# A change to a kernel

A Trainium2 kernel in Tile for eight cores. Each change is traced through the code before it is run; then its result is given, and at the end why.

## The inputs

From the reference program:

~~~python
kernel_name = 'mk_sandwich_d1_jaxref_r4_d56d23'
~~~

The reference program's inputs, by name, type and shape, before any split over the cores:

~~~text
L0_attn_x: bfloat16 [4, 1024, 512]
L0_attn_Wq: bfloat16 [512, 512]
L0_attn_Wk: bfloat16 [512, 128]
L0_attn_Wv: bfloat16 [512, 128]
L0_attn_Wo: bfloat16 [512, 512]
L0_ffn_gate_w: bfloat16 [64, 512]
L0_ffn_gate_up_proj: bfloat16 [64, 512, 384]
L0_ffn_down_proj: bfloat16 [64, 192, 512]
L0_ffn_shared_gate_w: bfloat16 [384, 512]
L0_ffn_shared_up_w: bfloat16 [384, 512]
L0_ffn_shared_down_w: bfloat16 [512, 384]
~~~

## The kernel

This version passes the check below. Parts that the changes do not touch are left out, as marked.

~~~python
import numpy as np
import concourse.bass as bass
import concourse.tile as tile
from concourse import mybir
from concourse.kernels.custom_comms.mesh import tile_mesh_allgather_device, tile_mesh_alltoall_device
G = [list(range(8))]
W8 = ("core_a", "core_b", "hbm")
BF = mybir.dt.bfloat16
F32 = mybir.dt.float32
I32 = mybir.dt.int32
U32 = mybir.dt.uint32
ALU = mybir.AluOpType
ACTF = mybir.ActivationFunctionType
AX = mybir.AxisListType
NB, S, D, E, CAP, I_, SI = 4, 1024, 512, 64, 128, 192, 384
T = NB * S
# ... lines 17 to 27 left out
def _tables():
# ... lines 29 to 31 left out
    fr = np.outer(np.arange(S, dtype=np.float32), inv)
    c, s = np.cos(fr), np.sin(fr)
    rope = np.zeros((128, S), np.float32)
    for h in range(4):
        for d in range(16):
            rope[32 * h + d] = c[:, d // 2]
            rope[32 * h + 16 + d] = (-1.0 if d % 2 == 0 else 1.0) * s[:, d // 2]
# ... lines 39 to 63 left out
    return rope.astype(bf), big, small
def kernel(tc: tile.TileContext, ins: dict, outs: list) -> None:
# ... lines 66 to 83 left out
    ):
        xs = cp.tile([128, NB, D], BF, name="xs")
# ... lines 86 to 92 left out
        for b in range(1, NB):
            nc.sync.dma_start(out=xs[:, b, :], in_=xv[:, b, :])
        ident, tri, rep = big[:, 0:128], big[:, 128:256], big[0:32, 256:384]
        hsel = big[:, 384:388]
        neg = big[:, 388:516]
        selb = big[:, 516:516 + 1024].rearrange("p (b s) -> p b s", b=8)
        diag = big[:, 1540:1540 + 64]
        iota16 = big[:, 1604:1620]
        lt8 = big[:, 1620:1684].rearrange("p (e f) -> p e f", e=8)
        iota1 = big[:, 1684:1812]
        wks = cp.tile([128, 4, 16], BF, name="wks")
        nc.scalar.dma_start(out=wks[:], in_=wk[:, :].rearrange("(k p) c -> p k c", p=128))
        wb = cp.tile([128, 4, 48], BF, name="wb")
        nc.scalar.dma_start(out=wb[:, :, 32:48], in_=wv[:, :].rearrange("(k p) c -> p k c", p=128))
        rope = cp.tile([128, S], BF, name="rope")
        nc.scalar.dma_start(out=rope[:], in_=rope_d[:, :])
        ropk = cp.tile([48, S], BF, name="ropk")
        nc.scalar.dma_start(out=ropk[0:32, :], in_=rope_d[0:32, :])
        mhalf = cp.tile([128, 4], F32, name="mhalf")
        nc.gpsimd.memset(mhalf[:], -0.5)
        nc.vector.memset(ropk[32:48, :], 1.0)
        wa = cp.tile([128, 4, 4, 32], BF, name="wa")
        wqv = wqs[:].rearrange("p k (h d) -> p (k h) d", h=4)
        wav = wa[:].rearrange("p k h d -> p (k h) d")
        nc.gpsimd.tensor_copy(wav[:, :, 0:16], wqv)
        nc.gpsimd.tensor_copy(wav[:, :, 16:32:2], wqv[:, :, 1:16:2])
        nc.gpsimd.tensor_copy(wav[:, :, 17:32:2], wqv[:, :, 0:16:2])
        nc.gpsimd.tensor_copy(wb[:, :, 0:16], wks[:])
        nc.gpsimd.tensor_copy(wb[:, :, 16:32:2], wks[:, :, 1:16:2])
        nc.gpsimd.tensor_copy(wb[:, :, 17:32:2], wks[:, :, 0:16:2])
        xtab = dp.tile([T + 128, D], BF, name="xtab")
# ... lines 124 to 147 stand in the diff
                nc.tensor.transpose(ps[:, k, :], src[:, 128 * k:128 * k + 128], ident)
            o = wp.tile([128, 4, 128], BF, name=name, bufs=bufs)
            nc.vector.tensor_copy(o[:], ps[:])
            return o
        state = [dict() for _ in range(NB)]
        mv0 = cp.tile([128, NB, 2], F32, name="mv0")
        r0 = cp.tile([128, NB], F32, name="r0")
        ve0 = cp.tile([128, NB], F32, name="ve0")
        xTs = []
        for grp in ((0,), (1, 2, 3)):
            lo, hi = grp[0], grp[-1] + 1
            for b in grp:
                st6 = wp.tile([128, 6], F32, name="st6")
                nc.vector.bn_stats(st6[:], xs[:, b, :])
                nc.vector.bn_aggr(mv0[:, b, :], st6[:])
            nc.vector.tensor_scalar(ve0[:, lo:hi], mv0[:, lo:hi, 1], EPS, None, ALU.add)
            nc.gpsimd.tensor_tensor(r0[:, lo:hi], ve0[:, lo:hi], mhalf[:, lo:hi], ALU.pow)
            for b in grp:
                xn = wp.tile([128, D], BF, name="xn")
                nc.vector.tensor_scalar(xn[:], xs[:, b, :], mv0[:, b, 0:1], r0[:, b:b + 1], ALU.subtract, ALU.mult)
                xTs.append(transpose4(xn, "xT", bufs=4))
        for b in range(NB):
            xall = wp.tile([128, 8, 512], BF, name="xall", tag="b8", bufs=4)
            tile_mesh_allgather_device(tc, xall[:], xTs[b][:].rearrange("p k t -> p (k t)"),
                                       "R p f -> S p R f", replica_groups=G)
            state[b]["xall"] = xall
        xl = state[3]["xall"]
        small = cp.tile([128, 40], F32, name="small")
        wos = cp.tile([128, 4, D], BF, name="wos")
        gws = cp.tile([64, D], BF, name="gws")
        sgs = [pp.tile([128, D], BF, name=f"sg{c}", tag="xg", bufs=10) for c in range(3)]
        sus = [pp.tile([128, D], BF, name=f"su{c}", tag="xg", bufs=10) for c in range(3)]
        sds = [pp.tile([128, SI], BF, name=f"sd{c}", tag="xg", bufs=10) for c in range(4)]
        gus = cp.tile([128, 8, 4, SI], BF, name="gus")
        dns = cp.tile([96, 8, 2, D], BF, name="dns")
        zer = cp.tile([128, 1, D], BF, name="zer")
# ... lines 184 to 187 left out
        for b in range(NB):
# ... lines 189 to 191 left out
            vps.append(vp)
        sentinel = dp.tile([128, 2], BF, name="sentinel")
        hold = nc.sync.dma_start(out=sentinel[:, :], in_=xl[:, 7, 0:2])
        with tc.issue_after(hold.ins):
# ... lines 196 to 200 left out
            for c in range(3):
                nc.sync.dma_start(out=sgs[c][:], in_=sg[128 * c:128 * c + 128, :])
                nc.sync.dma_start(out=sus[c][:], in_=su[128 * c:128 * c + 128, :])
# ... lines 204 to 207 left out
                    nc.sync.dma_start(out=gus[:, e, k], in_=gup[e, 128 * k:128 * k + 128, :])
                for k in range(2):
                    nc.sync.dma_start(out=dns[:, e, k], in_=dwn[e, 96 * k:96 * k + 96, :])
            nc.sync.dma_start(out=xtab[T:T + 128, :], in_=zer[:, 0, :])
            for i in range(12):
                nc.sync.dma_start(out=ptab[256 * i:256 * (i + 1), :].rearrange("(k p) d -> p k d", p=128),
                                  in_=zer[:].to_broadcast([128, 2, D]))
            nc.sync.dma_start(out=ptab[T:T + 128, :], in_=zer[:, 0, :])
        sgT = cp.tile([128, 4, SI], BF, name="sgT")
        suT = cp.tile([128, 4, SI], BF, name="suT")
        sdT = cp.tile([128, 3, D], BF, name="sdT")
        gwT = cp.tile([128, 4, E], BF, name="gwT")
        def wT_gate():
            ps = misc([128, 4, 64], BF)
            for k in range(4):
                nc.tensor.transpose(ps[:, k, :], gws[:, 128 * k:128 * k + 128], ident[0:64, 0:64])
            nc.vector.tensor_copy(gwT[:], ps[:])
        def wT_up(src, dst, k):
            ps = misc([128, 3, 128], BF)
            for c in range(3):
                nc.tensor.transpose(ps[:, c, :], src[c][:, 128 * k:128 * k + 128], ident)
            nc.vector.tensor_copy(dst[:, k, :], ps[:].rearrange("p c t -> p (c t)"))
        def wT_down(k):
            ps = misc([128, 4, 128], BF)
            for c in range(4):
                nc.tensor.transpose(ps[:, c, :], sds[c][:, 128 * k:128 * k + 128], ident)
            nc.vector.tensor_copy(sdT[:, k, :], ps[:].rearrange("p c t -> p (c t)"))
        def qkv_units(b):
            st = state[b]
            st["qp"] = wp.tile([128, S], BF, name="qp")
# ... lines 238 to 259 stand in the diff
                nc.tensor.matmul(pk[:], rep, st["kb"][0:32, sl], start=True, stop=True)
                nc.vector.tensor_scalar(st["kp"][:, sl], pk[:], 1.0, 0.0, ALU.mult, ALU.max,
                                        accum_out=st["km"][:, n:n + 1])
            def vrow(n):
                pv = misc([128, 4, 16], F32)
                for j in range(4):
                    jj = 4 * n + j
                    nc.tensor.matmul(pv[:, j, :], st["kb"][32:48, 128 * jj:128 * jj + 128], ident[32:48, 32:48],
                                     start=True, stop=True)
                nc.vector.tensor_copy(vps[b][:, 4 * n:4 * n + 4, 0:16], pv[:])
            def bound():
                qp, kp, km = st["qp"], st["kp"], st["km"]
                ex = wp.tile([128, 5], F32, name="exb")
                nc.vector.tensor_scalar(qp[:], qp[:], 1.0, 0.0, ALU.mult, ALU.max, accum_out=ex[:, 0:1])
                nc.vector.tensor_scalar(qp[:], qp[:], 1.0, 0.0, ALU.mult, ALU.min, accum_out=ex[:, 1:2])
                nc.vector.tensor_scalar(kp[:], kp[:], 1.0, 0.0, ALU.mult, ALU.min, accum_out=ex[:, 2:3])
                nc.vector.scalar_tensor_tensor(ex[:, 3:4], ex[:, 1:2], -1.0, ex[:, 0:1], ALU.mult, ALU.max)
                nc.vector.tensor_tensor(km[:, 0:1], km[:, 0:1], km[:, 1:2], ALU.max)
                nc.vector.scalar_tensor_tensor(ex[:, 4:5], ex[:, 2:3], -1.0, km[:, 0:1], ALU.mult, ALU.max)
                bd = wp.tile([128, 1], BF, name="bd")
                nc.vector.tensor_tensor(bd[:], ex[:, 3:4], ex[:, 4:5], ALU.mult)
                st["bd"] = bd
            def flag():
                pf = misc([1, 4], F32)
                nc.tensor.matmul(pf[:], st["bd"][:], hsel, start=True, stop=True)
                fx = wp.tile([1, 1], F32, name="fx")
                nc.vector.tensor_reduce(fx[:], pf[:], AX.X, ALU.max)
# ... lines 287 to 295 stand in the diff
                js = [0, 1, 2, 3] if J == 0 else [4, 0, 5, 1, 6, 2, 7, 3]
                for n, j in enumerate(js):
                    steps.append((b, J, j, n == 0, n == len(js) - 1))
        accs = {}
        def s_exp(b, J, j, first, last):
            st = state[b]
            qp, kp = st["qp"], st["kp"]
            qo = 128 * max(0, j - 4 * J)
            pts = []
            for hp in range(2):
                sp = psS.tile([128, 2, 512], F32, name="sp", tag="sp")
                for hh in range(2):
                    h = 2 * hp + hh
                    hs = slice(32 * h, 32 * h + 32)
                    nc.tensor.matmul(sp[:, hh, qo:512], kp[hs, 128 * j:128 * j + 128],
                                     qp[hs, 512 * J + qo:512 * J + 512], start=True, stop=(j < 4 * J),
                                     skip_group_check=True)
                if j >= 4 * J:
                    for hh in range(2):
                        nc.tensor.matmul(sp[:, hh, qo:qo + 128], ident, neg, start=False, stop=True,
                                         skip_group_check=True)
                pt = pp.tile([128, 2, 512], BF, name="pt", bufs=5)
                nc.scalar.activation(pt[:, :, qo:512], sp[:, :, qo:512], ACTF.Exp, scale=0.25)
                pts.append(pt)
            return pts, qo
        def pv_step(b, J, j, first, last, pts, qo):
            if first:
                accs[(b, J)] = psA.tile([128, 512], F32, name="acc", tag="acc")
            acc = accs[(b, J)]
            for h in range(4):
# ... lines 326 to 331 left out
        def exact_attention(b):
            st = state[b]
            qp, kp, on = st["qp"], st["kp"], st["on"]
            fl = nc.values_load(st["fl"][0:1, 0:1], min_val=0, max_val=1)
            with tc.If(fl > 0):
                sc = wp.tile([128, 2, 1024], F32, name="sc", tag="b8", bufs=4)
                pb = wp.tile([128, 4, 1024], BF, name="pb", tag="b8", bufs=4)
                ssb, kcol = sc[:, 0], sc[:, 1]
                prob, pT, bias = pb[:, 0], pb[:, 1].rearrange("p (j q) -> p j q", j=8), pb[:, 2]
# ... lines 341 to 343 left out
                with tc.For_i(0, 8) as i:
                    nc.vector.tensor_scalar(bias, kcol, qi[:], -1.0e30, ALU.is_gt, ALU.mult)
                    for h in range(4):
                        qh = pb[:, 3, 128 * h:128 * h + 128]
                        nc.vector.tensor_scalar(qh, qp[:, bass.ds(i * 128, 128)], hsel[:, h:h + 1], None, ALU.mult)
# ... lines 349 to 351 left out
                        nc.vector.tensor_tensor(ssb, sp[:].rearrange("p n c -> p (n c)"), bias, ALU.add)
# ... lines 353 to 361 left out
                        for j in range(8):
                            nc.tensor.matmul(po[:], pT[:, j, :], vps[b][:, j, :], start=(j == 0), stop=(j == 7))
                        rx = wp.tile([128, 1], F32, name="rx", bufs=1)
                        nc.vector.reciprocal(rx[:], po[:, 16:17])
                        nc.vector.tensor_scalar(on[:, bass.ds(i, 1), h, :], po[:, 0:16].unsqueeze(1), rx[:], None, ALU.mult)
                    nc.vector.tensor_scalar(qi[:], qi[:], 128.0, None, ALU.add)
        def norm_out(b, J):
            st = state[b]
            if "on" not in st:
                st["on"] = wp.tile([128, 8, 4, 16], BF, name="on")
            on, asb = st["on"], st["asb"]
            ps = misc([128, 4, 4, 32], F32)
            for i in range(4):
                nc.tensor.matmul(ps[:, i].rearrange("p h d -> p (h d)"), asb[:, 128 * i:128 * i + 128], ident,
                                 start=True, stop=True)
            rc = wp.tile([128, 4, 4, 1], F32, name="rc")
            nc.vector.reciprocal(rc[:], ps[:, :, :, 16:17])
            nc.vector.tensor_tensor(on[:, 4 * J:4 * J + 4], ps[:, :, :, 0:16],
                                    rc[:].to_broadcast([128, 4, 4, 16]), ALU.mult)
            if J == 1:
                exact_attention(b)
                of = wp.tile([128, 8, 64], BF, name="of")
                tile_mesh_alltoall_device(tc, of[:], on[:].rearrange("p i h d -> p i (h d)"), replica_groups=G)
                st["of"] = of
        mws = cp.tile([128, NB, 8, 16], BF, name="mws")
        def post_units(b):
            st = state[b]
            def u1():
                st["oT"] = transpose4(st["of"][:].rearrange("p r f -> p (r f)"), "oT")
            def u2():
# ... lines 392 to 404 stand in the diff
            def u4():
                xn2 = wp.tile([128, D], BF, name="xn2")
                nc.vector.tensor_scalar(xn2[:], st["z"][:], st["mv2"][:, 0:1], st["r2"][:], ALU.subtract, ALU.mult)
                st["xn2"] = xn2
                if b == NB - 1:
                    st["xa"] = wp.tile([128, 8, D], BF, name="xa", tag="b8", bufs=4)
                    dst = st["xa"][:]
                else:
                    dst = xtab[S * b:S * b + S, :].rearrange("(r p) f -> p r f", p=128)
                tile_mesh_allgather_device(tc, dst, xn2[:], "R p f -> S p R f", replica_groups=G,
                                           stream="last" if b == NB - 1 else None)
            def u4b():
                st["x2T"] = transpose4(st["xn2"], "xT", bufs=4)
            def u5():
                pg = misc([128, E], F32)
                for k in range(4):
                    nc.tensor.matmul(pg[:], st["x2T"][:, k, :], gwT[:, k, :], start=(k == 0), stop=(k == 3))
                lg = wp.tile([128, E + 2], F32, name="lg")
                nc.vector.memset(lg[:, E:E + 2], -3.0e38)
                nc.vector.tensor_copy(lg[:, 0:E], pg[:])
                m8 = wp.tile([128, 8], F32, name="m8")
                nc.vector.max(m8[:], lg[:, 0:E])
                nm = wp.tile([128, 1], F32, name="nm")
                nc.vector.tensor_scalar(nm[:], m8[:, 0:1], -1.0, None, ALU.mult)
                nc.vector.memset(m8[:, 6:8], -3.0e38)
                lr = wp.tile([128, E + 2], F32, name="lr")
                nc.vector.match_replace(lr[:], m8[:], lg[:], 3.0e38)
                mw = wp.tile([128, 8, 16], BF, name="mw")
                lrv = lr[:, 0:E].rearrange("p (r e) -> p r e", r=8)
                nc.vector.tensor_scalar(mw[:, :, 0:8], lrv, 1.0e38, None, ALU.is_ge)
# ... lines 435 to 438 left out
            def u6():
# ... lines 440 to 445 left out
            return [(0, .22, .33, u1), (1.2, .85, .75, u2), (1.5, 0, 1.35, u3), (1.5, 0, .46, u4), (1.2, .22, .33, u4b), (1.2, .15, .75, u5), (1.5, 0, .3, u6)]
        def shared_units(b):
            st = state[b]
            def s1():
                st["pgt"] = misc([128, 3, 128], F32)
                for c in range(3):
                    for k in range(4):
                        nc.tensor.matmul(st["pgt"][:, c, :], sgT[:, k, 128 * c:128 * c + 128], st["x2T"][:, k, :],
# ... lines 454 to 457 left out
            def s2():
                put = misc([128, 3, 128], F32)
                for c in range(3):
                    for k in range(4):
                        nc.tensor.matmul(put[:, c, :], suT[:, k, 128 * c:128 * c + 128], st["x2T"][:, k, :],
                                         start=(k == 0), stop=(k == 3))
                tg = wp.tile([128, 3, 128], F32, name="tg", bufs=1)
                nc.vector.scalar_tensor_tensor(tg[:], st["th"][:], 1.0, st["pgt"][:], ALU.add, ALU.mult)
# ... lines 466 to 470 left out
        def route_units(b, tail):
# ... lines 472 to 474 left out
            def r1():
                C = misc([128, 8, 8], F32)
# ... lines 477 to 486 left out
                nc.vector.tensor_scalar(pos[:], pos[:], 1, None, ALU.subtract)
# ... lines 488 to 494 left out
                if b + 1 < NB:
                    with nc.allow_low_precision("counts up to 32 are exact in bf16"):
                        ms = wp.tile([128, 8], BF, name="ms")
                        nc.vector.tensor_reduce(ms[:], M[:, :, 0:8].rearrange("p t e -> p e t"), AX.X, ALU.add)
                        if b:
                            nc.vector.tensor_tensor(ms[:], ms[:], msum[0][:], ALU.add)
# ... lines 501 to 507 left out
            def r2():
# ... lines 509 to 520 left out
            return [(4.5, .3, .8, r1), (1, 0, 1.1, r2a), (.5, 0, .8, r2)]
        def slots(b0, nb):
            Gp = misc([128, 3, 64], F32)
            n = 0
            for b in range(b0, b0 + nb):
                HIt = state[b]["HI"][:].rearrange("p (t e) a -> p t (e a)", t=8)
                LV = state[b]["LV"]
                for t in range(8):
                    nc.tensor.matmul(Gp[:], HIt[:, t, :], LV[:, t].rearrange("p v e b -> p v (e b)"),
                                     start=(n == 0), stop=(n == 8 * nb - 1))
                    n += 1
            gm = wp.tile([128, 3, 64], BF, name="gm")
            nc.vector.tensor_tensor(gm[:], Gp[:], diag.unsqueeze(1).to_broadcast([128, 3, 64]), ALU.mult)
            R = misc([128, 3, 8], F32)
            gmv = gm[:].rearrange("p v (e b) -> p b v e", b=8)
            for bb in range(8):
                nc.tensor.matmul(R[:], selb[:, bb, :], gmv[:, bb], start=(bb == 0), stop=(bb == 7))
            rs = wp.tile([128, 3, 8], F32, name="rsb")
            nc.vector.tensor_copy(rs[:], R[:])
            inv = wp.tile([128, 8], F32, name="inv")
            nc.vector.tensor_scalar(inv[:], rs[:, 0], 0.5, small[:, 1:2], ALU.is_lt, ALU.mult)
            ia = wp.tile([128, 8], F32, name="ia")
            nc.vector.scalar_tensor_tensor(ia[:], rs[:, 0], 128.0, rs[:, 1], ALU.mult, ALU.add)
            idx = wp.tile([128, 8], U32, name="idx")
            nc.vector.scalar_tensor_tensor(idx[:], ia[:], -128.0, inv[:], ALU.add, ALU.add)
            wsl = wp.tile([128, 8], F32, name="wsl")
            nc.vector.tensor_scalar(wsl[:], rs[:, 2], 0.5, None, ALU.mult)
            return idx, wsl, rs
        def gathers(idx):
            xgs = []
            for e in range(8):
                xg = pp.tile([128, D], BF, name="xg", tag="xg", bufs=10)
                nc.gpsimd.indirect_dma_start(xg[:], None, xtab[:, :], bass.IndirectOffsetOnAxis(ap=idx[:, e:e + 1], axis=0))
                xgs.append(xg)
            return xgs
        def expert_pieces(n, trans, xT, wsl, outs, wid):
            gu, hd = {}, {}
            def up(e, half):
                if half == 0:
                    gu[e] = psS.tile([96, 4, 128], F32, name="gu", tag="sp")
                for c in (2 * half, 2 * half + 1):
# ... lines 562 to 564 left out
                if half == 0:
# ... lines 566 to 568 left out
            def hidden(e):
                tg = wp.tile([96, 2, 128], F32, name="etg")
                nc.vector.scalar_tensor_tensor(tg[:], hd[e][:], 1.0, gu[e][:, 0:2, :], ALU.add, ALU.mult)
# ... lines 572 to 574 left out
            def down(e):
# ... lines 576 to 578 left out
                if e % 2 == 0:
                    outs.append(pp.tile([128, 2, 512], BF, name="eo", tag="pt", bufs=5))
                nc.scalar.activation(outs[-1][:, e % 2, :], po[:], ACTF.Copy, scale=wsl[:, e:e + 1])
            pieces = [lambda: trans(0)] if trans else []
            for e in range(n):
                if trans and e < n - 1:
                    pieces.append(lambda e=e: trans(e + 1))
                pieces.append(lambda e=e: up(e, 0))
                pieces.append(lambda e=e: up(e, 1))
                if e:
                    pieces.append(lambda e=e: (down(e - 1), hidden(e)))
                else:
                    pieces.append(lambda e=e: hidden(e))
            pieces.append(lambda: down(n - 1))
            return pieces
        ae = {}
        def active_experts():
            ms = msum[0]
            c1 = misc([128, 8], F32)
            nc.tensor.matmul(c1[:], ones[:], ms[:], start=True, stop=True)
            act = wp.tile([128, 8], F32, name="act", bufs=1)
            nc.vector.tensor_scalar(act[:], c1[:], CAP - 0.5, None, ALU.is_lt)
            t64 = wp.tile([128, 8, 8], F32, name="t64", bufs=1)
            nc.vector.tensor_tensor(t64[:], lt8, act[:].unsqueeze(1).to_broadcast([128, 8, 8]), ALU.mult)
            rk = wp.tile([128, 8], F32, name="rk", bufs=1)
            nc.vector.tensor_reduce(rk[:], t64[:], AX.X, ALU.add)
            nc.vector.scalar_tensor_tensor(rk[:], act[:], -100.0, rk[:], ALU.mult, ALU.add)
            ia = wp.tile([128, 8], F32, name="iam", bufs=1)
            nc.vector.tensor_scalar(ia[:], iota16[:, 0:8], 100.0, None, ALU.subtract)
            P = cp.tile([128, 8, 8], BF, name="P")
            nc.vector.tensor_tensor(P[:], rk[:].unsqueeze(1).to_broadcast([128, 8, 8]),
                                    ia[:].unsqueeze(2).to_broadcast([128, 8, 8]), ALU.is_equal)
            ids = cp.tile([128, 9], I32, name="ids")
            with nc.allow_low_precision("one-hot sums of small integers"):
                nc.vector.tensor_tensor(t64[:], P[:], iota16[:, 0:8].unsqueeze(1).to_broadcast([128, 8, 8]), ALU.mult)
                nc.vector.tensor_reduce(ids[:, 0:8], t64[:], AX.X, ALU.add)
                nc.vector.tensor_reduce(ids[:, 8:9], act[:], AX.X, ALU.add)
                nc.vector.tensor_tensor(t64[:], P[:], ms[:].unsqueeze(1).to_broadcast([128, 8, 8]), ALU.mult)
                msr = cp.tile([128, 8], BF, name="msr")
                nc.vector.tensor_reduce(msr[:], t64[:], AX.X, ALU.add)
            ae["P"], ae["ids"], ae["msr"] = P, ids, msr
        def first_slots():
            ae["sl1"] = slots(0, 3)
        def first_gathers():
            ae["xg1"] = gathers(ae["sl1"][0])
        def positions(g):
            M = mws[:, NB - 1]
            gs = slice(4 * g, 4 * g + 4)
            tm = wp.tile([128, 16, 4, 8], BF, name="tm", bufs=1)
            nc.vector.tensor_tensor(tm[:], M.rearrange("p t (v e) -> p (t v) e", v=2).unsqueeze(2).to_broadcast([128, 16, 4, 8]),
                                    ae["P"][:, gs, :].unsqueeze(1).to_broadcast([128, 16, 4, 8]), ALU.mult)
            mr = wp.tile([128, 8, 2, 4], BF, name="mr2", bufs=1)
            with nc.allow_low_precision("one-hot selection is exact"):
                nc.vector.tensor_reduce(mr[:].rearrange("p t v a -> p (t v) a"), tm[:], AX.X, ALU.add)
            C = misc([128, 8, 4], F32)
            nc.tensor.matmul(C[:], ones[:], ae["msr"][:, gs].unsqueeze(1).to_broadcast([128, 8, 4]),
                             start=True, stop=False, skip_group_check=True)
            nc.tensor.matmul(C[:], tri, mr[:, :, 0, :], start=False, stop=False, skip_group_check=True)
            for t in range(7):
                nc.tensor.matmul(C[:, t + 1:8, :], ones[:], mr[:, t:t + 1, 0, :].to_broadcast([128, 7 - t, 4]),
                                 start=False, stop=(t == 6), skip_group_check=True)
# ... lines 640 to 647 stand in the diff
            oh = []
            for t in range(8):
                if t % 2 == 0:
                    o2 = wp.tile([128, 2, 4, 128], BF, name=f"oh{t}", tag=("qp", "kp")[t // 4])
                o = o2[:, t % 2]
                for a in range(4):
                    nc.vector.tensor_scalar(o[:, a, :], iota1, pos[:, t, a:a + 1], None, ALU.is_equal)
                oh.append(o)
                for k in range(4):
                    nc.tensor.matmul(gp[k // 2][:, k % 2, :], xa[:, t, 128 * k:128 * k + 128],
                                     o.rearrange("p a s -> p (a s)"), start=(t == 0), stop=(t == 7))
            xk = []
            for k in range(4):
                xt = pp.tile([128, 512], BF, name=f"xk{k}", tag="xg", bufs=10)
                if k % 2:
                    nc.scalar.copy(xt[:], gp[k // 2][:, k % 2, :])
                else:
                    nc.vector.tensor_copy(xt[:], gp[k // 2][:, k % 2, :])
                xk.append(xt)
            ws = misc([128, 4], F32)
            for a in range(4):
                for t in range(8):
                    nc.tensor.matmul(ws[:, a:a + 1], oh[t][:, a, :], mr[:, t, 1, a:a + 1], start=(t == 0), stop=(t == 7))
            wsl = wp.tile([128, 4], F32, name="wsl2", bufs=1)
            nc.vector.tensor_scalar(wsl[:], ws[:], 0.5, None, ALU.mult)
            dt = {}
            def disp(a):
                ps = misc([128, 8, 128], BF)
                for t in range(8):
# ... lines 677 to 685 stand in the diff
            for n, pc in enumerate(pieces):
                pc()
                if n % 3 == 0 and len(dt) < 4:
                    disp(len(dt))
            for t2 in range(4):
                sp = psS.tile([128, 2, 512], F32, name="cmb", tag="sp")
                for h in range(2):
                    for a in range(4):
                        nc.tensor.matmul(sp[:, h, :], dt[a][:, 2 * t2 + h, :], eo[a // 2][:, a % 2, :],
                                         start=(a == 0), stop=(a == 3))
                if g == 0:
                    nc.vector.tensor_copy(part[:, 2 * t2, :], sp[:, 0, :])
                    nc.scalar.copy(part[:, 2 * t2 + 1, :], sp[:, 1, :])
                else:
                    nc.vector.tensor_tensor(part[:, 2 * t2:2 * t2 + 2, :], part[:, 2 * t2:2 * t2 + 2, :], sp[:], ALU.add)
        def scatter(idx, outs, e):
            nc.gpsimd.indirect_dma_start(ptab[:, :], bass.IndirectOffsetOnAxis(ap=idx[:, e:e + 1], axis=0),
                                         outs[e // 2][:, e % 2, :], None, compute_op=ALU.add)
        def collect(b, src):
            pr = wp.tile([128, 8, D], BF, name="pr", tag="b8", bufs=4)
            tile_mesh_alltoall_device(tc, pr[:], src, replica_groups=G, stream=(None, "f1", "f2", "last")[b])
            state[b]["pr"] = pr
        def final(b):
            st = state[b]
            pr = st["pr"]
            ps = misc([128, 512], F32)
            for k in range(3):
# ... lines 713 to 719 stand in the diff
            nc.vector.scalar_tensor_tensor(cc[:], mv[:, 0:1], rr[:], st["mr"][:], ALU.mult, ALU.add)
            yo = wp.tile([128, D], BF, name="yo")
            nc.vector.tensor_scalar(yo[:], y[:], cc[:], None, ALU.subtract)
            ya = wp.tile([128, 8, D], BF, name="ya", tag="b8", bufs=4)
            tile_mesh_allgather_device(tc, ya[:], yo[:], "R p f -> S p R f", replica_groups=G,
                                       stream=(None, "f1", "f2", "last")[b])
            nc.sync.dma_start(out=out[b], in_=ya[:])
        class Chain:
            def __init__(self, units, start=0.0):
# ... lines 729 to 735 stand in the diff
                    dve -= d
                    if ch.u:
                        ch.ready = now + ch.u[0][0]
                        if ch.u[0][0] > 0 and ch not in force:
# ... lines 740 to 756 stand in the diff
            for i, stp in enumerate(steps):
                b, J, j, first, last = stp
                k = i % 12
                if k == 0 and b:
                    run_chains([qch], now, 0, 0, force=[qch])
# ... lines 762 to 774 stand in the diff
                if norm:
                    norm_out(*norm)
                    pe, dve = pe - .25, dve - 1.0
                norm = prev[0][:2] if prev is not None and prev[0][4] else None
                now += 1.3 * dur[k]
                prev = cur
            pv_step(*prev[0], *prev[1])
# ... lines 782 to 789 stand in the diff
            def halves(b):
                s1, s2 = (u[3] for u in shared_units(b))
# ... lines 792 to 833 stand in the diff
~~~

## The check

Each version is built for the chip and then run in the instruction-level simulator with its race detector on. The run must end, and the outputs must be finite and agree with the reference within bounds. A version can fail by a data race, a semaphore race, a deadlock, NaN or inf, wrong values, a read of memory that it has not written, or a refusal by the build. The simulator fills memory that was never written with NaN and refuses most reads of bytes that still belong to an earlier tile. Tile gives a tile its slot at its first write; tiles of one tag take their slots in the order in which the code first writes them, while other ready work may be reordered; a deadlock over slots is found when the kernel is built.

## Change 1, to the kernel above

~~~diff
--- before.py
+++ after.py
@@ -124,24 +124,27 @@
         ptab = dp.tile([T + 128, D], BF, name="ptab")
         def misc(shape, dt):
             return psM.tile(shape, dt, name="m", tag="m")
-        def rstd(var, n, name):
-            r = wp.tile([128, n], F32, name=name)
-            ve = wp.tile([128, n], F32, name=name + "e")
-            q = wp.tile([128, n], F32, name=name + "q")
+        def rstd(var, name, pool):
+            r = wp.tile([128, 1], F32, name=name)
+            ve = wp.tile([128, 1], F32, name=name + "e")
             nc.vector.tensor_scalar(ve[:], var, EPS, None, ALU.add)
+            if pool:
+                nc.gpsimd.tensor_tensor(r[:], ve[:], mhalf[:, 0:1], ALU.pow)
+                return r
+            q = wp.tile([128, 1], F32, name=name + "q")
             nc.vector.tensor_scalar(q[:].bitcast(I32), ve[:].bitcast(I32), 1, None, ALU.arith_shift_right)
             nc.vector.tensor_scalar(r[:].bitcast(I32), q[:].bitcast(I32), -1, 0x5F3759DF, ALU.mult, ALU.add)
-            for _ in range(3):
-                nc.vector.tensor_tensor(q[:], r[:], r[:], ALU.mult)
-                nc.vector.scalar_tensor_tensor(q[:], q[:], -0.5, ve[:], ALU.mult, ALU.mult)
-                nc.vector.scalar_tensor_tensor(r[:], q[:], 1.5, r[:], ALU.add, ALU.mult)
+            for c in (3.0, 12.0, 768.0):
+                nc.vector.tensor_scalar(q[:], r[:], r[:], ve[:], ALU.mult, ALU.mult)
+                nc.vector.scalar_tensor_tensor(r[:], q[:], c, r[:], ALU.subtract, ALU.mult)
+            nc.vector.tensor_scalar(r[:], r[:], -1.0 / 8192, None, ALU.mult)
             return r
-        def lnstats(src, name):
+        def lnstats(src, name, pool=False):
             st = wp.tile([128, 6], F32, name=name + "s")
             nc.vector.bn_stats(st[:], src)
             mv = wp.tile([128, 2], F32, name=name + "mv")
             nc.vector.bn_aggr(mv[:], st[:])
-            return mv, rstd(mv[:, 1:2], 1, name + "r")
+            return mv, rstd(mv[:, 1:2], name + "r", pool)
         def transpose4(src, name, bufs=2):
             ps = misc([128, 4, 128], BF)
             for k in range(4):
@@ -238,22 +241,29 @@
             st["kb"] = wp.tile([48, S], BF, name="kb")
             st["kp"] = wp.tile([128, S], BF, name="kp")
             st["km"] = wp.tile([128, 2], F32, name="km")
-            def kv(n):
+            half = {}
+            def kv(n, hf):
                 xa = st["xall"][:].rearrange("p r (k t) -> p k r t", k=4)
                 sl = slice(512 * n, 512 * n + 512)
-                pb = misc([48, 512], F32)
-                for k in range(4):
+                if hf == 0:
+                    half["k"] = misc([48, 512], F32)
+                pb = half["k"]
+                for k in (2 * hf, 2 * hf + 1):
                     nc.tensor.matmul(pb[:].rearrange("p (r t) -> p r t", r=4), wb[:, k, :],
                                      xa[:, k, 4 * n:4 * n + 4, :], start=(k == 0), stop=(k == 3))
-                nc.vector.tensor_tensor(st["kb"][:, sl], pb[:], ropk[:, sl], ALU.mult)
-            def q(n):
+                if hf:
+                    nc.vector.tensor_tensor(st["kb"][:, sl], pb[:], ropk[:, sl], ALU.mult)
+            def q(n, hf):
                 xa = st["xall"][:].rearrange("p r (k t) -> p k r t", k=4)
                 sl = slice(512 * n, 512 * n + 512)
-                ps = misc([128, 512], F32)
-                for k in range(4):
+                if hf == 0:
+                    half["q"] = misc([128, 512], F32)
+                ps = half["q"]
+                for k in (2 * hf, 2 * hf + 1):
                     nc.tensor.matmul(ps[:].rearrange("p (r t) -> p r t", r=4), wa[:, k].rearrange("p h d -> p (h d)"),
                                      xa[:, k, 4 * n:4 * n + 4, :], start=(k == 0), stop=(k == 3))
-                nc.vector.tensor_tensor(st["qp"][:, sl], ps[:], rope[:, sl], ALU.mult)
+                if hf:
+                    nc.vector.tensor_tensor(st["qp"][:, sl], ps[:], rope[:, sl], ALU.mult)
             def krep(n):
                 sl = slice(512 * n, 512 * n + 512)
                 pk = misc([128, 512], F32)
@@ -287,9 +297,14 @@
                 fl = wp.tile([1, 1], I32, name="fl")
                 nc.vector.tensor_scalar(fl[:], fx[:], 4.0 * MAX_SCORE, None, ALU.is_gt)
                 st["fl"] = fl
-            return [(0, .85, .6, lambda: kv(0)), (.01, .85, .6, lambda: q(0)), (1, .45, .73, lambda: (krep(0), vrow(0))),
-                    (.01, .85, .6, lambda: kv(1)), (.01, .85, .6, lambda: q(1)), (1, .45, .73, lambda: (krep(1), vrow(1))),
-                    (.01, 0, .8, bound), (1, .1, .2, flag)]
+            units = []
+            for n in range(2):
+                for hf in range(2):
+                    units.append((0, .43, .6 * hf, lambda n=n, hf=hf: kv(n, hf)))
+                for hf in range(2):
+                    units.append((0, .43, .6 * hf, lambda n=n, hf=hf: q(n, hf)))
+                units += [(.5, .22, .6, lambda n=n: krep(n)), (0, .22, .13, lambda n=n: vrow(n))]
+            return units + [(0, 0, .8, bound), (1, .1, .2, flag)]
         steps = []
         for b in range(NB):
             for J in range(2):
@@ -392,13 +407,13 @@
                 ps = misc([128, 512], F32)
                 for k in range(4):
                     nc.tensor.matmul(ps[:], st["oT"][:, k, :], wos[:, k, :], start=(k == 0), stop=(k == 3))
-                st["mv"], st["r"] = lnstats(ps[:], "lna")
+                st["mv"], st["r"] = lnstats(ps[:], "lna", b == NB - 1)
                 st["y"] = ps
             def u3():
                 z = cp.tile([128, D], F32, name=f"z{b}")
                 nc.vector.scalar_tensor_tensor(z[:], st["y"][:], st["r"][:], xs[:, b, :], ALU.mult, ALU.add)
                 st["z"] = z
-                st["mv2"], st["r2"] = lnstats(z[:], "lnb")
+                st["mv2"], st["r2"] = lnstats(z[:], "lnb", b == NB - 1)
                 mr = cp.tile([128, 1], F32, name=f"mr{b}")
                 nc.vector.tensor_tensor(mr[:], st["mv"][:, 0:1], st["r"][:], ALU.mult)
                 st["mr"] = mr
@@ -640,8 +655,11 @@
             pos = wp.tile([128, 8, 4], F32, name="pos2", bufs=1)
             nc.vector.tensor_tensor(pos[:], C[:], mr[:, :, 0, :], ALU.mult)
             return mr, pos
-        def last_round(g, part):
+        def last_round(g, part, fill):
             st = state[NB - 1]
+            ids = ae["ids"]
+            reg = [nc.values_load(ids[0:1, 4 * g + a:4 * g + a + 1], engines={mybir.EngineType.PE}, min_val=0, max_val=7)
+                   for a in range(4)]
             mr, pos = positions(g)
             xa = st["xa"]
             gp = [psS.tile([128, 2, 512], F32, name="gp", tag="sp") for _ in range(2)]
@@ -677,9 +695,11 @@
                     nc.tensor.transpose(ps[:, t, :], oh[t][:, a, :], ident)
                 dt[a] = wp.tile([128, 8, 128], BF, name=f"dt{a}", tag=("kb", "LV")[a // 2], bufs=(2, 3)[a // 2])
                 nc.vector.tensor_copy(dt[a][:], ps[:])
-            ids = ae["ids"]
-            reg = [nc.values_load(ids[0:1, 4 * g + a:4 * g + a + 1], engines={mybir.EngineType.PE}, min_val=0, max_val=7)
-                   for a in range(4)]
+            if fill:
+                for e in range(2, 8):
+                    fill(4)
+                    scatter(sl1[0], eo1, e)
+                fill(1)
             eo = []
             pieces = expert_pieces(4, None, lambda a, k: xk[k][:, 128 * a:128 * a + 128], wsl, eo,
                                    lambda a: bass.ds(reg[a], 1))
@@ -713,7 +733,7 @@
                 nc.tensor.matmul(ps[:], st["hs"][:, k, :], sdT[:, k, :], start=(k == 0), stop=False)
             for q in range(8):
                 nc.tensor.matmul(ps[:], ident, pr[:, q, :], start=False, stop=(q == 7))
-            mv, rr = lnstats(ps[:], "lnf")
+            mv, rr = lnstats(ps[:], "lnf", b == NB - 1)
             y = wp.tile([128, D], F32, name="y")
             nc.vector.scalar_tensor_tensor(y[:], ps[:], rr[:], st["z"][:], ALU.mult, ALU.add)
             cc = wp.tile([128, 1], F32, name="cc")
@@ -729,7 +749,7 @@
                 self.u, self.ready = list(units), start + units[0][0]
         def run_chains(chains, now, pe, dve, force=()):
             for ch in list(chains):
-                while ch.u and (ch in force or (ch.ready <= now and pe > 0 and dve > 0)):
+                while ch.u and (ch in force or (ch.ready <= now and pe >= .7 * ch.u[0][1] and dve >= .7 * ch.u[0][2])):
                     _, p, d, fn = ch.u.pop(0)
                     fn()
                     pe -= p
@@ -740,17 +760,17 @@
                             break
             return pe, dve
         wunits = [(0, .15, .3, wT_gate)]
-        wunits += [(0, .2, .3, lambda s_=s_, d_=d_, k=k: wT_up(s_, d_, k)) for s_, d_ in ((sgs, sgT), (sus, suT)) for k in range(4)]
-        wunits += [(0, .22, .35, lambda k=k: wT_down(k)) for k in range(3)]
+        wtail = [lambda s_=s_, d_=d_, k=k: wT_up(s_, d_, k) for s_, d_ in ((sgs, sgT), (sus, suT)) for k in range(4)]
+        wtail += [lambda k=k: wT_down(k) for k in range(3)]
         dur = [1.8, 1.4, .95, .55, 1.8, 1.8, 1.4, 1.8, .95, 1.8, .55, 1.8]
         eng = {mybir.EngineType.PE, mybir.EngineType.Activation, mybir.EngineType.DVE, mybir.EngineType.Pool}
         with tc.manual_schedule(engines=eng):
             u0 = qkv_units(0)
-            for u in u0[:6]:
+            for u in u0[:-2]:
                 u[3]()
             now, pe, dve = 0.0, 0.0, 0.0
             u1q = qkv_units(1)
-            qch = Chain(u0[6:] + [(2, *u1q[0][1:])] + u1q[1:], 2.0)
+            qch = Chain(u0[-2:] + [(2, *u1q[0][1:])] + u1q[1:], 2.0)
             wch = Chain(wunits, 18.0)
             low = [wch]
             prev = norm = None
@@ -762,13 +782,11 @@
                     if b + 1 < NB:
                         qch = Chain(qkv_units(b + 1), now + 4.0)
                     pch = post_units(b - 1) + route_units(b - 1, False)
-                    if b == 3:
-                        pch += [(.01, .02, 1.5, active_experts), (.01, .8, 1.2, first_slots), (.01, 0, 0, first_gathers)]
-                    low = low[:-1] + [Chain(pch, now + 4.0)] + low[-1:]
+                    low = low + [Chain(pch, now + 4.0)]
                 cur = (stp, s_exp(*stp))
                 if prev is not None:
                     pv_step(*prev[0], *prev[1])
-                pe = min(pe, .3) + max(0, 1.1 * dur[k] - .75)
+                pe = min(pe, .4) + max(0, 1.1 * dur[k] - .75)
                 dve = min(dve, .5) + 1.1 * dur[k]
                 pe, dve = run_chains([qch] + low, now, pe, dve)
                 low = [c for c in low if c.u]
@@ -782,8 +800,17 @@
             norm_out(3, 1)
             for c in low:
                 run_chains([c], now, 0, 0, force=[c])
-            sl1, xg1 = ae["sl1"], ae["xg1"]
             eo1, xT1 = [], {}
+            u1, u2, u3, u4, u4b, u5, u6 = (u[3] for u in post_units(3))
+            sl1 = slots(0, 3)
+            for w in wtail:
+                w()
+            u1()
+            u2()
+            u3()
+            u4()
+            xg1 = gathers(sl1[0])
+            active_experts()
             def trans1(e):
                 xT1[e] = transpose4(xg1[e], "xgT")
             bg = expert_pieces(8, trans1, lambda e, k: xT1[e][:, k, :], sl1[1], eo1, lambda e: e)
@@ -792,42 +819,32 @@
                 return [s1, s2]
             for b in range(3):
                 bg += halves(b)
+            wn = 0
             def fillbg(n):
                 for _ in range(n):
                     if bg:
                         bg.pop(0)()
-            u1, u2, u3, u4, u4b, u5, u6 = (u[3] for u in post_units(3))
-            fillbg(4)
-            u1()
-            fillbg(1)
-            u2()
-            fillbg(3)
-            u3()
-            fillbg(4)
-            u4()
             u4b()
-            scatter(sl1[0], eo1, 0)
-            fillbg(1)
             u5()
-            fillbg(3)
-            scatter(sl1[0], eo1, 1)
             u6()
-            fillbg(8)
-            scatter(sl1[0], eo1, 2)
+            nact = nc.values_load(ae["ids"][0:1, 8:9], min_val=0, max_val=8)
+            fillbg(5)
+            for e in range(2):
+                fillbg(4)
+                scatter(sl1[0], eo1, e)
+            part = wp.tile([128, 8, D], BF, name="part", tag="b8", bufs=4)
+            last_round(0, part, fillbg)
             fillbg(len(bg))
+            for b in range(2):
+                collect(b, ptab[S * b:S * b + S, :].rearrange("(r p) f -> p r f", p=128))
+            with tc.If(nact > 4):
+                last_round(1, part, None)
+            collect(3, part[:])
             h1, h2 = halves(3)
             h1()
             h2()
-            nact = nc.values_load(ae["ids"][0:1, 8:9], min_val=0, max_val=8)
-            part = wp.tile([128, 8, D], BF, name="part", tag="b8", bufs=4)
-            last_round(0, part)
-            for e in range(3, 8):
-                scatter(sl1[0], eo1, e)
-            with tc.If(nact > 4):
-                last_round(1, part)
-            collect(3, part[:])
-            for b in range(3):
-                collect(b, ptab[S * b:S * b + S, :].rearrange("(r p) f -> p r f", p=128))
+            final(0)
+            collect(2, ptab[S * 2:S * 3, :].rearrange("(r p) f -> p r f", p=128))
+            final(1)
             final(3)
-            for b in range(3):
-                final(b)
+            final(2)
~~~

### Trace

1. The hunks in order.
 - `rstd` loses `n` and gains `pool`; Newton is rescaled; wp tiles are [128,1].
 - `kv` and `q` split in halves, holding a `misc` PSUM tile (tag "m") across units.
 - The unit list is rebuilt; `krep` and `vrow` become separate units.
 - u2, u3 and `final` pass `b == NB - 1` as `pool`.
 - `last_round` gains `fill`; `values_load` of ids moves up; scatters 2..7 move inside it.
 - `run_chains` uses .7 thresholds; `wunits` keeps only `wT_gate`, the rest becomes `wtail`.
 - `low` ordering changes; `active_experts`, slots and gathers move to the tail.
 - The tail is reordered: collects, `halves(3)`, finals (tags b8, xg, pt, xT).

2. `rstd` arithmetic. The true step is r' = -0.5·r·(v·r² - 3). Trip one, c=3: r1 = -2·t1. Trip two: q = 4·v·t1², so (q-12)·r1 = 4·(v·t1²-3)·(-2·t1) = 16·t2. Trip three: q = 256·v·t2², so (q-768)·16·t2 = -8192·t3. The factor `-1.0 / 8192` gives t3. `r[:]` and `ve[:]` as pointer scalars are both F32 [128,1], so they share a dtype as the Trainium skill's page on DVE scalar operands requires. Exact.

3. Pool branch. Does GpSimd touch PSUM when the source is `ps`? `bn_stats` and `bn_aggr` on the Vector engine produce `mv` in SBUF; `ve` is SBUF; the `pow` reads `ve` and `mhalf[:, 0:1]`, memset at the start. No PSUM operand. Legal.

4. Half units: can a held "m" slot block its own second half? The psM depth is on left-out lines. `u2` also holds `st["y"]` until `u3`, so with only two slots, y plus an open half plus a third `misc` (for instance `norm_out`) would stop PE for ever. The budgets decide, so they are run by hand.
 - Batch 0: i=5 (pe 1.63) runs kv(0) and q(0) complete, then `norm_out`. i=7 (pe 1.24) runs kv(1) whole and q(1,0), leaving pe -.05. i=8 has pe .245 < .301. i=9 closes it. No other chain is ready, since wch waits for 18.
 - i=10 runs krep and vrow; i=11 runs bound, then wT_gate.
 - Batch 1: qch and pch are ready at 25.58. i=14 (pe .695) runs kv(0,0), leaving .265, so the half stays open; u1 (needs .154) takes one rotating tile. u2 needs .595 and cannot start. i=16 closes kv and runs q(0). i=17 runs krep, vrow and kv(1) whole, then `norm_out(1,0)` with no half open. i=18 opens q(1,0), leaving .025. i=19 closes it, then u2 opens y with pe .825. The remaining qch units are krep, vrow, bound and flag, with no half left. u3 fires at i=20, where .945 meets a threshold of .945, or at i=21; either is safe.

5. Batch 2: pch0 leftovers and pch1 share the calls. i=26 opens kv(0,0), u6 runs, u1 of pch1 takes one tile. i=28 closes kv and runs q(0). i=29 completes kv(1), and r1 is not ready (51.82 > 51.61). `norm_out(2,0)` follows with nothing held. i=30 opens q(1,0), and r1 needs .21 against .025. i=31 closes q(1) before r1; u2 sees .525 < .595. u2 comes at i=33, after the last half, and u3 at i=35. Batch 3 has no new qch. An open half therefore never meets a held y, and even two slots suffice on the printed costs. The body of r1 is partly left out; it never runs during an open half.

6. `gwT` before `u5`: wch is now first in `low`, and wT_gate runs at i=11, before any u5. `sgT`, `suT` and `sdT` are read only by `halves` and `final`; `for w in wtail: w()` precedes both. Closed.

7. Tag "xg", 10 slots: sgs, sus and sds fill ten; `wtail` is written before `gathers`, so its transposes free them. `xk` needs four while eight xg exist. Before `last_round(0)`, 5+4+4 = 13 pieces run, which include trans 0..3, so four xg are free and two slots were spare. Closed.

8. Scatters against `outs`. bg has 1+7+16+8+1 = 33 expert pieces plus 6 halves = 39. down(0) is piece 9, down(1) 13, down(2) 17, down(3) 21, down(4) 25, down(5) 29, down(6) 32, down(7) 33. Scatter e=0 comes after 9 and e=1 after 13; inside `last_round`, e=2 after 17, then 21, 25, 29, 33, and e=7 after 37. Every index finds its `outs` entry written. All eight scatters happen once.

9. `fill(1)` runs piece 38, s1 of b=2, leaving `pgt` held until piece 39 after `last_round(0)`. Does that starve "m"? `disp` takes one tile, copied out by DVE immediately; any tile inside `down` is drained by the following activation. One rotating slot is enough. `gp` (tag sp) is copied to xk before the fill starts, so the fill's `gu` tiles are not blocked by it.

10. Tag "pt", 5 slots: eo1 takes four and `eo` two. All scatters are issued on Pool ahead of `eo`, so their reads release slots without depending on it. The `oh` tiles take two in qp and two in kp; dt takes two in kb and two in LV, whose batch readers finished in `slots(0, 3)`. Closed.

11. Tag "b8", 4 slots: xa, part, pr0, pr1 fill it after xall is gone. pr3 is first written after `last_round(1)`, the last reader of xa. Then ya0 takes part's or pr0's slot (collect(3) has read part, final(0)'s matmuls have read pr0). pr2 takes the other; ya1 follows pr1; ya3 and ya2 follow pr3, ya0 or pr2. Each allocation depends only on earlier work. No cycle.

12. Collectives: on each named stream, the all-to-all still precedes its all-gather: None 0,0; f1 1,1; last 3,3; f2 2,2. Every core writes the same order, and the `If` on `nact` holds none, so cores that disagree on the branch still match. collect(0) and collect(1) read `ptab` after all eight scatters in program order, and Tile orders the accesses. The bodies of the collective helpers are not printed.

13. `values_load` reads `ids` after `active_experts()`, which now runs before u4b; `ids[0:1, 8:9]` likewise. `msum[0]` comes from the route units of b=2, forced before. `slots(0, 3)` also follows that forcing. `sl1` and `eo1` inside `last_round` are closure names, assigned before the call. `positions` reads `mws[:, 3]` after u5 and u6. `halves(3)` reads x2T after u4b; four "xT" slots hold the four x2T. Closed.

14. Weighing: no fault is established. The riskiest new access is the `misc` tile held between `kv(n, 0)` and `kv(n, 1)`; it closes because `run_chains([qch] + low, ...)` serves qch first and u2's .595 threshold never passes while a half is open. The tail scatter, slot and stream orders all count out. Hidden pool depths and cut bodies leave some risk of a slot deadlock. The forecast is a pass.

Verdict before the run: it passes the check (chance of passing: 77 in 100).

### Result

The version passed the check.

## Why change 1 passed

A near version deadlocked:

~~~text
concourse.bass_interp.DeadlockException: Deadlock detected!
Tile pr_3542 (needed by I-3545, InstRemoteDMABroadcastHostgenTriggerAnt from custom_comms/mesh.py::135) is waiting for a slot of tag 'b8' of pool 'work' (bufs=4); all of that tag's slots are held by part_2875, pr_3527, pr_3534, xa_2653.
If the tiles on a line above must be live at the same time, raise bufs= for their tag or give some of them another tag.
Core 0, ins I-3546, InstRegisterAlu from custom_comms/mesh.py::135 deadlocked waiting for instruction I-3545, InstRemoteDMABroadcastHostgenTriggerAnt from custom_comms/mesh.py::135 to start in instruction I-3546
[cut]
~~~

From that version to this one:

~~~diff
--- before.py
+++ after.py
@@ -836,5 +836,5 @@
             last_round(0, part, fillbg)
             fillbg(len(bg))
-            for b in range(3):
+            for b in range(2):
                 collect(b, ptab[S * b:S * b + S, :].rearrange("(r p) f -> p r f", p=128))
             with tc.If(nact > 4):
@@ -845,5 +845,6 @@
             h2()
             final(0)
+            collect(2, ptab[S * 2:S * 3, :].rearrange("(r p) f -> p r f", p=128))
             final(1)
+            final(3)
             final(2)
-            final(3)
~~~

The change most easily breaks at tag `b8` (`bufs=4`). While the second `last_round` may still run, `xa` and `part` are live: its dispatch matmuls read `xa[:, t, ...]`, and `collect(3, part[:])` reads `part` afterwards. Only two slots remain for `pr` tiles, and the order of first writes must respect that.

The near version ran `for b in range(3)` there. Its message lists the holders as `part_2875, pr_3527, pr_3534, xa_2653`, with `pr_3542` waiting: with two `pr` tiles already held, it is the third, that of `collect(2, ...)`. Neither `pr` could be released, because their readers are in `final(0)` and `final(1)`, written later; `xa` and `part` still had readers to come, in the second `last_round` and in `collect(3, part[:])`, which also stand after the waiting collect. The build therefore found a cycle.

This version stops at `for b in range(2):`, so the four slots are exactly xa, part, pr0, pr1. The next `b8` tile is pr3, after `last_round(1, part, None)` has finished with xa. `final(0)` then takes ya0 once `collect(3, part[:])` has read part, and `collect(2, ...)` comes after `final(0)` has read pr0. Each later tile finds a slot whose readers are already written. The rule, that same-tag tiles are first written in code order, comes from the stated check; the message confirms the holders.

On a chip. No chip run of this version is shown, and a pass in the simulator leaves that open.

The trace in hindsight. The forecast was right, and step 11 decided it: its order xa, part, pr0, pr1, pr3, ya0, pr2 recounts correctly. Step 14 ranks the held `misc` tile as "the riskiest new access"; the near run shows that `b8`, the tag of step 11, is the one a small reordering deadlocks. Step 9 says "s1 of b=2, leaving `pgt` held until piece 39": piece 38 is s1 of b=2, 33 + 5, as counted. Step 8's counts 9, 13, 17, 21, 25, 29, 33, 37 recount correctly. Steps 4 and 5 rest on the unseen `psM` depth and a left-out `r1` body; the pass settles that no slot deadlock arises in this build. Step 12 rests on unprinted collective helpers.

To carry over. When collectives that fill same-tag tiles are moved ahead of their readers, list the tag's tiles in order of first write and check that each one past `bufs` reuses a slot whose last reader is written earlier.
